# Q/K three-part split for tiles 1–7 moved to an eight-step pipeline, with a parts buffer per tile and regrouped store/load semaphores

A Trainium2 kernel in raw Bass, reviewed for correctness before it was run.

## The reference

~~~python
import numpy as np
import jax
import jax.numpy as jnp
def _softmax(x, axis=-1):
    return jax.nn.softmax(x, axis=axis)
def _gelu(x):
    return jax.nn.gelu(x, approximate=True)
def _silu(x):
    return jax.nn.silu(x)
def _sigmoid(x):
    return jax.nn.sigmoid(x)
def _layernorm(x, axis=-1, eps=1e-05):
    m = jnp.mean(x, axis=axis, keepdims=True)
    v = jnp.var(x, axis=axis, keepdims=True)
    return (x - m) / jnp.sqrt(v + eps)
def _scatter_add(tgt, idx, src, axis=0):
    return tgt.at[idx].add(src)
def _segment_sum(src, seg, n):
    return jax.ops.segment_sum(src, seg, n)
kernel_name = 'mk_xattn_ffn_d1_seqx_r8_8a0d96'
def setup_inputs(seed: int=0):
    np.random.seed(seed)
    _w = jnp.asarray
    def _rec_inputs():
        import jax
        import jax.numpy as jnp
        _rk = jax.random.key(seed)
        x = 7.22e-05 + 1 * jax.random.normal(jax.random.fold_in(_rk, 1), (16, 64, 256), jnp.float32)
        _lenS = 64 - jax.random.randint(jax.random.fold_in(_rk, 7), (16,), 0, max(1, 64 // 4) + 1, jnp.int32)
        _lenS2 = 64 - jax.random.randint(jax.random.fold_in(_rk, 8), (16,), 0, max(1, 64 // 4) + 1, jnp.int32)
        _ctx_2048P = jax.random.normal(jax.random.fold_in(_rk, 11), (16, 16, 256), jnp.float32)
        _ctx_2048c = jax.random.dirichlet(jax.random.fold_in(_rk, 511), 0.3 * jnp.ones((16,), jnp.float32), (16, 64))
        _ctx_2048t = jnp.einsum('bsk,bkd->bsd', _ctx_2048c, _ctx_2048P)
        _ctx_2048t = _ctx_2048t * jax.lax.rsqrt(jnp.mean(jnp.square(_ctx_2048t)) + 1e-12) * 0.953939
        ctx_2048 = 4.13588e-05 + 0.999923 * (_ctx_2048t + 0.3 * jax.random.normal(jax.random.fold_in(_rk, 611), (16, 64, 256), jnp.float32))
        return (x, ctx_2048)
    x, ctx_2048 = _rec_inputs()
    def _L0_xattn_setup():
        import jax, jax.numpy as jnp
        import numpy as np
        N_HEAD = 8
        key = jax.random.key(seed)
        k1, k2, k3 = jax.random.split(key, 3)
        B, D, L = (4, 128, 256)
        q = jax.random.normal(k1, (B, D, L), dtype=jnp.float32)
        k = jax.random.normal(k2, (B, D, L), dtype=jnp.float32)
        v = jax.random.normal(k3, (B, D, L), dtype=jnp.float32)
        gamma = jnp.ones((), dtype=jnp.float32)
        return {'q': q, 'k': k, 'v': v, 'gamma': gamma}
    _L0_xattn_all = _L0_xattn_setup()
    _L0_xattn_in = {k: v for k, v in _L0_xattn_all.items() if k in ('gamma',)}
    del _L0_xattn_all
    def _L0_ffn_setup():
        import jax, jax.numpy as jnp
        import numpy as np
        EPS = 1e-05
        RMS_EPS = 1e-06
        def activation_quant(x, num_bits=8):
            qn = -2 ** (num_bits - 1)
            qp = 2 ** (num_bits - 1) - 1
            xf = x.astype(jnp.float32)
            s = qp / jnp.clip(jnp.max(jnp.abs(xf), axis=-1, keepdims=True), EPS, None)
            return (jnp.clip(jnp.round(xf * s), qn, qp) / s).astype(x.dtype)
        def weight_quant(w):
            wf = w.astype(jnp.float32)
            s = 1.0 / jnp.clip(jnp.mean(jnp.abs(wf)), EPS, None)
            return (jnp.clip(jnp.round(wf * s), -1.0, 1.0) / s).astype(w.dtype)
        def bit_linear(x, w):
            qx = x + jax.lax.stop_gradient(activation_quant(x) - x)
            qw = w + jax.lax.stop_gradient(weight_quant(w) - w)
            return jnp.einsum('bsh,oh->bso', qx, qw)
        def rms_norm(x, weight, eps=RMS_EPS):
            xf = x.astype(jnp.float32)
            var = jnp.mean(xf * xf, axis=-1, keepdims=True)
            return weight * (xf * jax.lax.rsqrt(var + eps)).astype(x.dtype)
        key = jax.random.key(seed)
        k1, k2, k3, k4 = jax.random.split(key, 4)
        B, S, H, I = (2, 256, 256, 1024)
        scale = 1.0 / np.sqrt(H)
        return {'x': jax.random.normal(k1, (B, S, H), dtype=jnp.float32), 'w_gate': jax.random.normal(k2, (I, H), dtype=jnp.float32) * scale, 'w_up': jax.random.normal(k3, (I, H), dtype=jnp.float32) * scale, 'w_down': jax.random.normal(k4, (H, I), dtype=jnp.float32) * (1.0 / np.sqrt(I)), 'ln_weight': jnp.ones((I,), dtype=jnp.float32)}
    _L0_ffn_all = _L0_ffn_setup()
    _L0_ffn_in = {k: v for k, v in _L0_ffn_all.items() if k in ('w_gate', 'w_up', 'w_down', 'ln_weight')}
    del _L0_ffn_all
    return {'x': x, 'ctx_2048': ctx_2048, 'L0_xattn_gamma': _L0_xattn_in['gamma'], 'L0_ffn_w_gate': _L0_ffn_in['w_gate'], 'L0_ffn_w_up': _L0_ffn_in['w_up'], 'L0_ffn_w_down': _L0_ffn_in['w_down'], 'L0_ffn_ln_weight': _L0_ffn_in['ln_weight']}
def reference(x, ctx_2048, L0_xattn_gamma, L0_ffn_w_gate, L0_ffn_w_up, L0_ffn_w_down, L0_ffn_ln_weight):
    import jax
    import jax.numpy as jnp
    def _L0_xattn_ref(q, k, v, gamma):
        import jax, jax.numpy as jnp
        import numpy as np
        N_HEAD = 8
        B, Dq, Lq = q.shape
        Dv, Lk = (v.shape[-2], v.shape[-1])
        h = N_HEAD
        dq = Dq // h
        dv = Dv // h
        qh = q.reshape(B, h, dq, Lq)
        kh = k.reshape(B, h, dq, Lk)
        vh = v.reshape(B, h, dv, Lk)
        scale = 1.0 / jnp.sqrt(jnp.asarray(dq, dtype=q.dtype))
        qk = jnp.einsum('bhdq,bhdl->bhql', qh, kh) * scale
        sm = jax.nn.softmax(qk, axis=-1)
        ret = jnp.einsum('bhql,bhdl->bhdq', sm, vh)
        ret = ret.reshape(B, Dv, Lq)
        return gamma * ret
    def _L0_ffn_ref(x, w_gate, w_up, w_down, ln_weight):
        import jax, jax.numpy as jnp
        import numpy as np
        EPS = 1e-05
        RMS_EPS = 1e-06
        def activation_quant(x, num_bits=8):
            qn = -2 ** (num_bits - 1)
            qp = 2 ** (num_bits - 1) - 1
            xf = x.astype(jnp.float32)
            s = qp / jnp.clip(jnp.max(jnp.abs(xf), axis=-1, keepdims=True), EPS, None)
            return (jnp.clip(jnp.round(xf * s), qn, qp) / s).astype(x.dtype)
        def weight_quant(w):
            wf = w.astype(jnp.float32)
            s = 1.0 / jnp.clip(jnp.mean(jnp.abs(wf)), EPS, None)
            return (jnp.clip(jnp.round(wf * s), -1.0, 1.0) / s).astype(w.dtype)
        def bit_linear(x, w):
            qx = x + jax.lax.stop_gradient(activation_quant(x) - x)
            qw = w + jax.lax.stop_gradient(weight_quant(w) - w)
            return jnp.einsum('bsh,oh->bso', qx, qw)
        def rms_norm(x, weight, eps=RMS_EPS):
            xf = x.astype(jnp.float32)
            var = jnp.mean(xf * xf, axis=-1, keepdims=True)
            return weight * (xf * jax.lax.rsqrt(var + eps)).astype(x.dtype)
        h = jax.nn.silu(bit_linear(x, w_gate)) * bit_linear(x, w_up)
        h = rms_norm(h, ln_weight)
        return bit_linear(h, w_down)
    x = x + _L0_xattn_ref(_layernorm(x, axis=-1), ctx_2048, ctx_2048, L0_xattn_gamma)
    x = x + _L0_ffn_ref(_layernorm(x, axis=-1), L0_ffn_w_gate, L0_ffn_w_up, L0_ffn_w_down, L0_ffn_ln_weight)
    return x
_drawn_inputs = setup_inputs
def setup_inputs(seed=0):
    import zlib
    import numpy as np
    out = dict(_drawn_inputs(seed))
    spreads = {'L0_ffn_ln_weight': (1.0, 0.2)}
    factors = {}
    for name, (base, spread) in spreads.items():
        noise = np.random.default_rng([zlib.crc32(name.encode()), seed]).standard_normal(out[name].shape)
        drawn = base * np.exp(spread * noise) if base else spread * noise
        out[name] = jnp.asarray(drawn.astype(out[name].dtype))
    for name, factor in factors.items():
        out[name] = (out[name] * factor).astype(out[name].dtype)
    return out
~~~

## The kernel before

This version passed the check below.

Parts that the change does not touch are left out, as marked.

~~~python
from contextlib import ExitStack
import concourse.bass as bass
from concourse import mybir
ALU = mybir.AluOpType
ACT = mybir.ActivationFunctionType
AX = mybir.AxisListType
F32 = mybir.dt.float32
BF16 = mybir.dt.bfloat16
P = 128
B, D, L = 16, 64, 256
HEADS = 8
DH = D // HEADS
ROWS = B * D
T = ROWS // P
BH = P // DH
HALF = BH // 2
HID = 1024
PARTS = 3
REP = DH * PARTS
STACK = REP * PARTS
STACK_M = STACK + PARTS
A_BANKS = 3
MBUF = 4
QT, LT, KC = L // P, L // P, L // P
IC = HID // P
NBUF = 3
LAG = 14
RING = 8
GROUP = 4
SCALE = float(DH) ** -0.5
EPS = 1e-5
RMS_EPS = 1e-6
QP = 127.0
ROUND = 12582912.0
N_W = float(HID * L)
DMA = 16
PE_CTX, PE_M, PE_OTR, PE_RET, PE_ATR = 15, 21, 64, 70, 82
PE_G0, PE_G1, PE_HTR0, PE_HTR1, PE_DOWN = 86, 88, 105, 108, 113
ACT_QK1, ACT_QK2, ACT_CTX, ACT_M, ACT_O, ACT_AQ, ACT_AT = -43, -37, 16, 20, 62, 79, 82
ACT_T0, ACT_T1, ACT_SQ, ACT_HQ, ACT_H0, ACT_H1 = 86, 87, 93, 101, 107, 108
DVE_DEN, DVE_NORM, DVE_X1, DVE_LN, DVE_AGGR, DVE_XN, DVE_AMAX = 64, 66, 69, 69, 70, 73, 73
DVE_GU0, DVE_H0, DVE_GU1, DVE_H1, DVE_HMAX, DVE_OUT = 88, 88, 89, 90, 95, 113
POOL_XHAT, POOL_QK1, POOL_QK3, POOL_M, POOL_RSTD = -41, -38, -33, 21, 71
POOL_A, POOL_HW0, POOL_HW1, POOL_CR, POOL_H = 77, 97, 100, 100, 101
SP_STORE, SP_LOAD, SP_OUT = -38, -27, 119
ACT_WS, WS_STEP, PE_W, DVE_W, POOL_WQ, DVE_WQ, WQ_STEP = 40, 4, 51, 51, 52, 54, 5
PE_WB, WB_STEP, WB_LAG = 56, 2, 0
BANK_CTX, BANK_M, BANK_OTR, BANK_RET, BANK_ATR, BANK_HTR0, BANK_HTR1, BANK_DOWN, BANK_W = 1, 1, 0, 0, 1, 0, 1, 0, 0
FIRST = -BH
PV_LAG = 2
PERIOD = 2 * BH
LAST = (PERIOD * (T - 1) + SP_OUT) // 2 + 2
N = BH * T
def tile_at(m, r):
    u, rest = divmod(m - r, PERIOD)
    return u if rest == 0 and 0 <= u < T else None
def half_at(m, r):
    k, rest = divmod(m - r, PERIOD // 2)
    return k if rest == 0 and 0 <= k < 2 * T else None
def unit(n):
    t, i = divmod(n, BH)
    return t, i, HALF * (i // HALF) + 2 * (i % GROUP) + (i % HALF) // GROUP
def build(nc, x, ctx_in, gamma, w_gate, w_up, w_down, ln_weight, out):
    q_scratch = nc.dram_tensor("q_scratch", (T, DH, PARTS, BH, L), BF16, kind="Internal").ap()
    k_scratch = nc.dram_tensor("k_scratch", (T, DH, PARTS, BH, L), BF16, kind="Internal").ap()
    x_rows = x.rearrange("(g b) d l -> g (b d) l", g=T)
    ctx_rows = ctx_in.rearrange("(g b) d l -> g (b d) l", g=T)
    out_rows = out.rearrange("(g b) d l -> g (b d) l", g=T)
    with ExitStack() as ctx:
        def sb(name, shape, dt=F32):
            return ctx.enter_context(nc.sbuf_tensor(name, shape, dt))
        def ps(name):
            return ctx.enter_context(nc.psum_tensor(name, [P, 512], F32))
        def sem(name):
            return ctx.enter_context(nc.semaphore(name))
        x_sb = sb("x_sb", [P, T, L])
        c_sb = sb("c_sb", [P, T, L])
        w_sb = sb("w_sb", [P, 3, HID * L // P])
        lnw = sb("lnw", [P, HID])
        gam = sb("gam", [P, 1])
        ident = sb("ident", [P, P])
        ident_b = sb("ident_b", [P, P], BF16)
        ones = sb("ones", [P, P])
        neg_half = sb("neg_half", [P, T])
        minus_one = sb("minus_one", [P, 1])
        stats = sb("stats", [P, T, 6])
        mv = sb("mv", [P, T, 2])
        rstd = sb("rstd", [P, T])
        shift = sb("shift", [P, T - 1])
        xhat = sb("xhat", [P, 2, L])
        rest = sb("rest", [P, 2, L])
        q_parts = sb("q_parts", [P, 2, PARTS, L], BF16)
        k_parts = sb("k_parts", [P, 2, PARTS, L], BF16)
        q_stack = sb("q_stack", [STACK_M, NBUF, BH, L], BF16)
        k_stack = sb("k_stack", [STACK_M, NBUF, BH, L], BF16)
        one_rows = sb("one_rows", [PARTS, L], BF16)
        mneg = sb("mneg", [P, MBUF, HALF * QT])
        mrest = sb("mrest", [P, HALF * QT])
        m_parts = sb("m_parts", [P, 2, PARTS, HALF * QT], BF16)
        mt = sb("mt", [PARTS * HALF * QT, 2, P], BF16)
        probs = sb("probs", [P, RING, LT * L])
        vt = sb("vt", [P, 2, LT, BH // 2, 2, 4 * DH])
        o_sb = sb("o_sb", [P, 2 * L])
        rden = sb("rden", [P, 2, QT, HALF])
        on = sb("on", [P, QT, 2, HALF, DH])
        x1 = sb("x1", [P, 2, L])
        stats2 = sb("stats2", [P, 6])
        mv2 = sb("mv2", [P, 2])
# ... lines 109 to 149 left out
        s_x = [sem(f"x_loaded{i}") for i in range(2)]
        s_c = [sem(f"ctx_loaded{i}") for i in range(3)]
        s_w = [sem(f"w_loaded{i}") for i in range(3)]
        s_lnw = sem("lnw_loaded")
        s_rows = sem("rows_of_ones_made")
        s_ident = sem("ident_made")
        s_const = sem("const_made")
        s_vt0 = sem("vt_cleared")
        s_xvar = sem("x_variance")
        s_rstd = sem("x_rstd")
        s_xhat = sem("xhat_made")
        s_p1 = sem("first_part")
        s_r1 = sem("first_rest")
        s_p2 = sem("second_part")
        s_p3 = sem("third_part")
        s_qst = [sem(f"q_stored{i}") for i in range(2)]
        s_kst = [[sem(f"k_part{c}_stored{i}") for i in range(2)] for c in range(PARTS)]
        s_ones = [sem(f"ones_loaded{i}") for i in range(NBUF)]
        s_stack = [sem(f"stack_loaded{i}") for i in range(NBUF)]
        s_first = sem("first_stack_half_loaded")
        s_a = sem("a_scores")
        s_red = sem("row_max")
        s_ms = sem("max_split")
        s_mt = sem("max_transposed")
        s_mtsb = sem("max_rows_copied")
        s_mrow = [sem(f"max_rows_loaded{i}") for i in range(2)]
        s_b = sem("b_scores")
        s_exp = sem("exps")
        s_pv = sem("outputs_summed")
        s_ctr = sem("ctx_transposed")
        s_vt = sem("vt_ready")
        s_oev = sem("o_copied")
# ... lines 182 to 215 left out
        s_ws = sem("w_abs_sums")
        s_wt = sem("w_totals")
        s_wm = sem("w_means")
        s_wr = sem("w_rounded")
        s_wq = sem("w_limited")
        s_wtr = sem("w_transposed")
        s_wT = sem("wT_act")
        s_wTd = sem("wT_dve")
        s_dve = sem("dve_chain")
        s_pool = sem("pool_chain")
        block = ctx.enter_context(nc.Block())
        def gate_up(u, c):
            return (psA[0], psA[1]) if (u, c) == (T - 1, 1) else (psG, psU)
        WB = {PE_WB + WB_STEP * k: k for k in range(12)}
        def store(eng, t, k, c):
            src, dst, done = ((k_parts, k_scratch, s_kst[c]), (q_parts, q_scratch, s_qst))[k]
            eng.dma_start(dst[t, :, c].rearrange("d b l -> b d l"), src[:, t % 2, c, :]).then_inc(done[t % 2], DMA)
        def first_rest(eng, t, k):
            eng.wait_ge(s_p1, 2 * t + k + 1)
            eng.tensor_tensor(rest[:, k, :], (c_sb[:, t, :], xhat[:, t % 2, :])[k], (k_parts, q_parts)[k][:, t % 2, 0, :],
                              ALU.subtract).then_inc(s_r1, 1)
        def third_part(eng, t, k):
            if t >= 2:
                eng.wait_ge((s_kst[2], s_qst)[k][t % 2], (DMA, PARTS * DMA)[k] * (t // 2))
            eng.wait_ge(s_p2, 2 * t + k + 1)
            part = (k_parts, q_parts)[k]
            eng.tensor_tensor(part[:, t % 2, 2, :], rest[:, k, :], part[:, t % 2, 1, :], ALU.subtract).then_inc(s_p3, 1)
        def weigh(eng, u, c):
            eng.wait_ge(s_h, 2 * u + c + 1)
            if u:
                eng.wait_ge(s_hq, u)
            else:
                eng.wait_ge(s_lnw, 2 * DMA)
            half = slice(c * 512, (c + 1) * 512)
            eng.tensor_tensor(hw[:, half], h[:, half], lnw[:, half], ALU.mult).then_inc(s_hw, 1)
        def load_k(eng, t, units, done):
            for c in range(PARTS):
                eng.wait_ge(s_kst[c][t % 2], DMA * (t // 2 + 1))
                row = k_scratch[t, :, c, units].rearrange("d b l -> d (b l)")
                eng.dma_start(k_stack[REP * c:REP * (c + 1), t % NBUF, units].rearrange("p b l -> p (b l)"),
                              row.unsqueeze(1).to_broadcast([DH, PARTS, row.shape[1]])).then_inc(done, DMA)
        def load_q(eng, t, units, done):
            eng.wait_ge(s_qst[t % 2], PARTS * DMA * (t // 2 + 1))
            rows = q_scratch[t, :, :, units].rearrange("d c b l -> (d c) (b l)")
            for c in range(PARTS):
                eng.dma_start(q_stack[REP * c:REP * (c + 1), t % NBUF, units].rearrange("p b l -> p (b l)"),
                              rows).then_inc(done, DMA)
        def load_ones(eng, t):
            eng.dma_start(k_stack[STACK:STACK_M, t],
                          one_rows[:, :].unsqueeze(1).to_broadcast([PARTS, BH, L])).then_inc(s_ones[t], DMA)
        @block.sync
        def _(sp):
            sp.dma_start(c_sb[:, 0, :], ctx_rows[0]).then_inc(s_c[0], DMA)
            sp.dma_start(x_sb[:, 0, :], x_rows[0]).then_inc(s_x[0], DMA)
            sp.dma_start(c_sb[:, 1, :], ctx_rows[1]).then_inc(s_c[1], DMA)
            sp.dma_start(x_sb[:, 1:T, :], x_rows[1:T].rearrange("g p l -> p g l")).then_inc(s_x[1], DMA)
            for c in range(PARTS):
                sp.wait_ge((s_p1, s_p2, s_p3)[c], 2)
                store(sp, 0, 1, c)
            load_q(sp, 0, slice(0, HALF), s_first)
            load_k(sp, 0, slice(HALF, BH), s_stack[0])
            load_q(sp, 0, slice(HALF, BH), s_stack[0])
            sp.wait_ge(s_rows, 1)
            load_ones(sp, 0)
            for m in range(2 * FIRST, 2 * LAST):
                t = tile_at(m, SP_STORE)
                if t:
                    for c in range(PARTS):
                        for k in range(2):
                            sp.wait_ge((s_p1, s_p2, s_p3)[c], 2 * t + k + 1)
                            store(sp, t, k, c)
                t = tile_at(m, SP_LOAD)
                if t:
                    if t >= NBUF:
                        sp.wait_ge(s_b, BH * (t - NBUF + 1))
                    load_k(sp, t, slice(0, BH), s_stack[t % NBUF])
                    load_q(sp, t, slice(0, BH), s_stack[t % NBUF])
                    if t < NBUF:
                        load_ones(sp, t)
                k = half_at(m, ACT_M)
                if k is not None:
                    t, half = divmod(k, 2)
                    sp.wait_ge(s_mtsb, k + 1)
                    sp.dma_start(q_stack[STACK:STACK_M, t % NBUF, half * HALF:(half + 1) * HALF, :]
                                 .rearrange("c b (q l) -> c (b q) l", q=QT), mt[:, k % 2, :]).then_inc(s_mrow[half], DMA)
                u = tile_at(m, SP_OUT)
                if u is not None:
                    sp.wait_ge(s_out, u + 1)
                    sp.dma_start(out_rows[u], y_sb[:, u % 2, :]).then_inc(s_st[u % 2], DMA)
            for i in range(2):
                sp.wait_ge(s_st[i], DMA * (T // 2))
        @block.tensor
        def _(pe):
            read = {}
            def take(bank, reader, count):
                if bank in read:
                    pe.wait_ge(*read[bank])
                read[bank] = (reader, count)
            def keep_clock(count):
                for _ in range(count):
                    pe.matmul(psB[0][:, :], aT[:, 0, :], wgT[:, 0, 0, 0:512], start=True, stop=True)
            pe.wait_ge(s_ident, 2)
            for m in range(2 * FIRST, 2 * LAST):
                n, after = divmod(m, 2)
                if not after and 0 <= n < N:
                    t, i, bh = unit(n)
                    if n == 0:
                        pe.wait_ge(s_first, 2 * PARTS * DMA)
                    if n == HALF or (t and i == 0):
                        pe.wait_ge(s_stack[t % NBUF], 2 * PARTS * DMA * (t // NBUF + 1))
                    if n >= A_BANKS:
                        pe.wait_ge(s_red, n - A_BANKS + 1)
                    for qt in range(QT):
                        mm = pe.matmul(psA[n % A_BANKS][:, qt * L:(qt + 1) * L],
                                       q_stack[0:STACK, t % NBUF, bh, qt * P:(qt + 1) * P],
                                       k_stack[0:STACK, t % NBUF, bh, :], start=True, stop=True)
                    mm.then_inc(s_a, 1)
                b = n - LAG
                if after and 0 <= b < N:
                    t, i, bh = unit(b)
                    if i % HALF == 0:
                        pe.wait_ge(s_mrow[i // HALF], DMA * (t + 1))
                    if b < NBUF * BH and i == 0:
                        pe.wait_ge(s_ones[t], DMA)
                    if b >= 2:
                        pe.wait_ge(s_exp, b - 1)
                    for lt in range(LT):
                        mm = pe.matmul(psB[b % 2][:, lt * L:(lt + 1) * L],
                                       k_stack[:, t % NBUF, bh, lt * P:(lt + 1) * P],
                                       q_stack[:, t % NBUF, bh, :], start=True, stop=True)
                    mm.then_inc(s_b, 1)
                g = (n - LAG - PV_LAG) // GROUP
                if after and (n - LAG - PV_LAG) % GROUP == GROUP - 1 and 0 <= g < N // GROUP:
                    t, i = divmod(g, BH // GROUP)
                    half, par = divmod(i, 2)
                    pe.wait_ge(s_exp, GROUP * (g + 1))
                    if i == 0:
# ... lines 353 to 355 left out
                    for lt in range(LT):
                        for j in range(GROUP):
                            mm = pe.matmul(psO[32 * j:32 * (j + 1), half * L:(half + 1) * L],
                                           vt[:, t % 2, lt, half * GROUP + j, par, :],
                                           probs[:, (GROUP * g + j) % RING, lt * L:(lt + 1) * L],
                                           start=(par == 0 and lt == 0), stop=(par == 1 and lt == LT - 1))
                    mm.then_inc(s_pv, 1)
                t = tile_at(m, PE_CTX)
                if t is not None:
                    take(BANK_CTX, s_vt, 2 * (t + 1))
                    pe.wait_ge(s_c[min(t, 2)], DMA)
                    for lt in range(LT):
                        mm = pe.transpose(banks[BANK_CTX][:, lt * P:(lt + 1) * P], c_sb[:, t, lt * P:(lt + 1) * P], ident[:, :])
                    mm.then_inc(s_ctr, 1)
                k = half_at(m, PE_M)
                if k is not None:
                    take(BANK_M, s_mtsb, k + 1)
                    pe.wait_ge(s_ms, k + 1)
                    pe.transpose(banks[BANK_M][0:PARTS * HALF * QT, 0:P // 2].bitcast(BF16),
                                 m_parts[:, k % 2].rearrange("p c n -> p (c n)"), ident_b[:, :]).then_inc(s_mt, 1)
                if m == PE_W:
# ... lines 377 to 379 left out
                if m in WB:
                    k = WB[m]
                    bank = banks[k % 2]
                    take(k % 2, (s_wT, s_wTd)[k % 2], k // 2 + 1)
                    w, r = divmod(k, 4)
                    pe.wait_ge(s_wq, w + 1)
                    for j in range(4):
                        if w < 2:
                            cc, kc = divmod(r, 2)
                            src = w_sb[:, w, (4 * cc + j) * L + kc * P:(4 * cc + j) * L + (kc + 1) * P]
                        else:
                            ic, hc = 2 * r + j // 2, j % 2
                            src = w_sb[:, w, hc * HID + ic * P:hc * HID + (ic + 1) * P]
                        mm = pe.transpose(bank[:, j * P:(j + 1) * P], src, ident[:, :])
                    mm.then_inc(s_wtr, 1)
                u = tile_at(m, PE_OTR)
# ... lines 396 to 416 left out
                for c, r in ((0, PE_G0), (1, PE_G1)):
                    u = tile_at(m, r)
                    if u is not None:
# ... lines 420 to 423 left out
                        if (u, c) == (T - 1, 1):
                            pe.wait_ge(s_red, N)
                        for w, bank, done, reader in ((0, gate_up(u, c)[0], s_g, s_gu), (1, gate_up(u, c)[1], s_u, s_h)):
                            if (u, c) != (T - 1, 1):
                                take(w, reader, 2 * u + c + 1)
                            for kc in range(KC):
                                mm = pe.matmul(bank[:, :], aT[:, kc, :], wgT[:, w, kc, c * 512:(c + 1) * 512],
                                               start=(kc == 0), stop=(kc == KC - 1))
                            mm.then_inc(done, 1)
                        if (u, c) == (T - 1, 1):
                            keep_clock(4)
# ... lines 435 to 440 left out
                for c, r in ((0, PE_HTR0), (1, PE_HTR1)):
                    u = tile_at(m, r)
                    if u is not None:
                        last = (u, c) == (T - 1, 0)
                        pe.wait_ge(*((s_hq, u + 1) if not last else (s_hq_last, 1)))
                        bank = banks[(BANK_HTR0, BANK_HTR1)[c]]
                        take((BANK_HTR0, BANK_HTR1)[c], *((s_hT, min(2 * u + c + 1, 2 * T - 1)) if not last else (s_hT_last, 1)))
                        for j in range(4):
                            ic = 4 * c + j
# ... lines 450 to 452 left out
                if u is not None:
                    take(BANK_DOWN, s_out, u + 1)
                    for ic in range(IC):
                        if ic == 0 and u == T - 1:
                            pe.wait_ge(s_hT_last, 1)
                        elif ic % (IC // 2) == 0:
                            pe.wait_ge(s_hT, min(2 * u + ic // 4 + 1, 2 * T - 1))
                        mm = pe.matmul(banks[BANK_DOWN][:, 0:L], hT[:, ic, :], wdT[:, ic, :], start=(ic == 0), stop=(ic == IC - 1))
                    mm.then_inc(s_y, 1)
        @block.scalar
        def _(act):
            act.wait_ge(s_c[0], DMA)
            act.activation(k_parts[:, 0, 0, :], c_sb[:, 0, :], ACT.Copy).then_inc(s_p1, 1)
            act.wait_ge(s_p1, 1)
            store(act, 0, 0, 0)
            act.wait_ge(s_r1, 1)
            act.activation(k_parts[:, 0, 1, :], rest[:, 0, :], ACT.Copy).then_inc(s_p2, 1)
            act.wait_ge(s_p2, 1)
            store(act, 0, 0, 1)
            act.wait_ge(s_xhat, 1)
            act.activation(q_parts[:, 0, 0, :], xhat[:, 0, :], ACT.Copy).then_inc(s_p1, 1)
            act.wait_ge(s_p3, 1)
            store(act, 0, 0, 2)
            act.wait_ge(s_r1, 2)
            act.activation(q_parts[:, 0, 1, :], rest[:, 1, :], ACT.Copy).then_inc(s_p2, 1)
            act.wait_ge(s_p3, 2)
            load_k(act, 0, slice(0, HALF), s_first)
            for m in range(2 * FIRST, 2 * LAST):
                n, after = divmod(m, 2)
                b = n - LAG
                if after and 0 <= b < N:
                    act.wait_ge(s_b, b + 1)
                    if b >= RING:
                        act.wait_ge(s_pv, (b - RING) // GROUP + 1)
                    act.activation(probs[:, b % RING, :], psB[b % 2][:, :], ACT.Exp, scale=SCALE).then_inc(s_exp, 1)
                t = tile_at(m, ACT_QK1)
                if t:
                    if t >= 2:
                        act.wait_ge(s_kst[0][t % 2], DMA * (t // 2))
                        act.wait_ge(s_qst[t % 2], PARTS * DMA * (t // 2))
                    act.wait_ge(s_c[min(t, 2)], DMA)
                    act.activation(k_parts[:, t % 2, 0, :], c_sb[:, t, :], ACT.Copy).then_inc(s_p1, 1)
                    act.wait_ge(s_xhat, t + 1)
                    act.activation(q_parts[:, t % 2, 0, :], xhat[:, t % 2, :], ACT.Copy).then_inc(s_p1, 1)
                t = tile_at(m, ACT_QK2)
                if t:
                    if t >= 2:
                        act.wait_ge(s_kst[1][t % 2], DMA * (t // 2))
                    for k in range(2):
                        act.wait_ge(s_r1, 2 * t + k + 1)
                        act.activation((k_parts, q_parts)[k][:, t % 2, 1, :], rest[:, k, :], ACT.Copy).then_inc(s_p2, 1)
                    if t == 1:
                        act.dma_start(c_sb[:, 2:T, :], ctx_rows[2:T].rearrange("g p l -> p g l")).then_inc(s_c[2], DMA)
                        for k, w in enumerate((w_gate, w_up, w_down)):
                            act.dma_start(w_sb[:, k, :].rearrange("p (c n) -> p c n", c=w.shape[0] // P),
                                          w.rearrange("(c p) n -> p c n", p=P)).then_inc(s_w[k], DMA)
                        act.dma_start(lnw[:, :], ln_weight.partition_broadcast(P)).then_inc(s_lnw, DMA)
                        act.dma_start(gam[:, :], gamma.partition_broadcast(P)).then_inc(s_lnw, DMA)
                k, off = divmod(m - ACT_WS, WS_STEP)
                if off == 0 and 0 <= k < 3:
                    act.wait_ge(s_w[k], DMA)
                    act.activation(unused[:, :], w_sb[:, k, :], ACT.Abs,
                                   accum_out=wsum[:, k:k + 1]).then_inc(s_ws, 1)
                    act.wait_ge(s_ws, k + 1)
                k = half_at(m, ACT_M)
                if k is not None:
                    act.wait_ge(s_mt, k + 1)
                    if k >= 2:
                        act.wait_ge(s_mrow[k % 2], DMA * (k // 2))
                    act.activation(mt[:, k % 2, :], banks[BANK_M][0:PARTS * HALF * QT, 0:P // 2].bitcast(BF16),
                                   ACT.Copy).then_inc(s_mtsb, 1)
                u = tile_at(m, ACT_O)
                if u is not None:
                    act.wait_ge(s_pv, (BH // GROUP) * (u + 1))
                    if u:
                        act.wait_ge(s_otr, u)
                    act.activation(o_sb[:, :], psO[:, :], ACT.Copy).then_inc(s_oev, 1)
                if m - WB_LAG in WB and WB[m - WB_LAG] % 2 == 0:
                    k = WB[m - WB_LAG]
                    act.wait_ge(s_wtr, k + 1)
                    w, r = divmod(k, 4)
                    cc, kc = divmod(r, 2)
                    dst = wgT[:, w, kc, 512 * cc:512 * (cc + 1)] if w < 2 else wdT[:, 2 * r:2 * r + 2, :].rearrange("p a b -> p (a b)")
                    act.activation(dst, psG[:, :], ACT.Identity, bias=-ROUND).then_inc(s_wT, 1)
                u = tile_at(m, ACT_AQ)
                if u is not None:
                    act.wait_ge(s_asig, u + 1)
                    if u:
                        act.wait_ge(s_atr, u)
                    act.activation(aq[:, :], xn[:, :], ACT.Identity, bias=ROUND, scale=a_sig[:, 0:1]).then_inc(s_aq, 1)
                u = tile_at(m, ACT_AT)
                if u is not None:
                    act.wait_ge(s_atr, u + 1)
# ... lines 546 to 558 left out
                if u is not None:
                    if u:
                        act.wait_ge(s_cr, u)
                    if u < T - 1:
                        act.wait_ge(s_h, 2 * u + 2)
                        act.activation(unused[:, 0:HID], h[:, :], ACT.Square, accum_out=ssq[:, 0:1]).then_inc(s_ssq, 1)
                    else:
                        for c in range(2):
                            act.wait_ge(s_h, 2 * u + c + 1)
# ... lines 568 to 570 left out
                if u is not None:
                    act.wait_ge(s_hsig, u + 1)
                    if u:
                        act.wait_ge(s_htr, 2 * u)
                    first = 0 if u < T - 1 else HID // 2
                    act.activation(hq[:, first:HID], hw[:, first:HID], ACT.Identity, bias=ROUND,
                                   scale=h_sig[:, 0:1]).then_inc(s_hq, 1)
                for c, r, bank in ((0, ACT_H0, banks[BANK_HTR0]), (1, ACT_H1, banks[BANK_HTR1])):
                    u = tile_at(m, r)
                    if u is not None and (u, c) != (T - 1, 0):
                        act.wait_ge(s_htr, 2 * u + c + 1)
                        if u:
                            act.wait_ge(s_y, u)
                        act.activation(hT[:, 4 * c:4 * c + 4, :].rearrange("p a b -> p (a b)"), bank[:, :],
                                       ACT.Identity, bias=-ROUND).then_inc(s_hT, 1)
                t = tile_at(m, ACT_CTX)
                if t is not None:
                    act.wait_ge(s_ctr, t + 1)
                    act.wait_ge(s_vt0, 4)
                    if t >= 2:
                        act.wait_ge(s_pv, (BH // GROUP) * (t - 1))
                    src = banks[BANK_CTX][:, 0:LT * P].rearrange("p (a b i d) -> p a b i d", a=LT, i=2, d=DH)
                    for i in range(2):
                        act.activation(vt[:, t % 2, :, :, i, 2 * DH * i:2 * DH * i + DH], src[:, :, :, i, :],
                                       ACT.Copy).then_inc(s_vt, 1)
        @block.vector
        def _(dve):
            links = [0]
            def link(ins):
                links[0] += 1
                ins.then_inc(s_dve, 1)
# ... lines 602 to 606 left out
            dve.wait_ge(s_rstd, 1)
            dve.tensor_scalar(xhat[:, 0, :], x_sb[:, 0, :], mv[:, 0, 0:1], rstd[:, 0:1],
                              ALU.subtract, ALU.mult).then_inc(s_xhat, 1)
            third_part(dve, 0, 0)
            dve.wait_ge(s_xhat, 1)
            first_rest(dve, 0, 1)
            third_part(dve, 0, 1)
            for m in range(2 * FIRST, 2 * LAST):
                n, after = divmod(m, 2)
                if m == 2 * FIRST:
                    dve.wait_ge(s_x[1], DMA)
# ... lines 618 to 622 left out
                    st.then_inc(s_xvar, 1)
                if after and 0 <= n < N:
                    k = n // HALF
                    if n % HALF == 0 and k >= MBUF:
# ... lines 627 to 642 left out
                if m - WB_LAG in WB and WB[m - WB_LAG] % 2 == 1:
# ... lines 644 to 647 left out
                    dve.wait_ge(s_wtr, k + 1)
                    dve.tensor_scalar(dst, psU[:, :], ROUND, None, ALU.subtract).then_inc(s_wTd, 1)
                u = tile_at(m, DVE_DEN)
                if u is not None:
                    dve.wait_ge(s_otr, u + 1)
                    o = banks[BANK_OTR][:, :].rearrange("p (a q b d) -> p a q b d", a=2, q=QT, d=2 * DH)
                    if u:
                        dve.wait_ge(s_on, 2 * u)
                    dve.reciprocal(rden[:, :, :, :], o[:, :, :, :, DH]).then_inc(s_den, 1)
                u = tile_at(m, DVE_NORM)
                if u is not None:
# ... lines 659 to 686 left out
                if u is not None:
                    dve.wait_ge(s_rstd2, u + 1)
                    if u:
                        dve.wait_ge(s_aq, u)
                    dve.tensor_scalar(xn[:, :], x1[:, u % 2, :], mv2[:, 0:1], rstd2[:, 0:1], ALU.subtract,
                                      ALU.mult).then_inc(s_xn, 1)
                u = tile_at(m, DVE_AMAX)
# ... lines 694 to 721 left out
                if u is not None:
# ... lines 723 to 728 left out
                    if u == T - 1:
# ... lines 730 to 743 left out
                        dve.tensor_scalar(hT[:, 0:IC // 2, :].rearrange("p a b -> p (a b)"), banks[BANK_HTR0][:, :],
                                          ROUND, None, ALU.subtract).then_inc(s_hT_last, 1)
                u = tile_at(m, DVE_OUT)
                if u is not None:
# ... lines 748 to 754 left out
        def _(pool):
            links = [0]
            def link(ins):
                links[0] += 1
                ins.then_inc(s_pool, 1)
# ... lines 760 to 769 left out
            pool.wait_ge(s_const, 3)
            pool.wait_ge(s_xvar, 1)
            link(pool.tensor_scalar(rstd[:, 0:1], mv[:, 0, 1:2], 1.0, EPS, ALU.mult, ALU.add))
            pool.tensor_tensor(rstd[:, 0:1], rstd[:, 0:1], neg_half[:, 0:1], ALU.pow).then_inc(s_rstd, 1)
            pool.wait_ge(s_xvar, 2)
            link(pool.tensor_scalar(rstd[:, 1:T], mv[:, 1:T, 1], 1.0, EPS, ALU.mult, ALU.add))
            link(pool.tensor_tensor(rstd[:, 1:T], rstd[:, 1:T], neg_half[:, 1:T], ALU.pow))
            link(pool.tensor_tensor(shift[:, :], mv[:, 1:T, 0], rstd[:, 1:T], ALU.mult))
            link(pool.tensor_scalar(shift[:, :], shift[:, :], -1.0, 0.0, ALU.mult, ALU.add))
            link(pool.memset(vt[:, :, :, :, :, :], 0.0))
            for i in range(2):
                for b in range(2):
                    pool.memset(vt[:, b, :, :, i, 2 * DH * i + DH:2 * DH * i + DH + 1], 1.0).then_inc(s_vt0, 1)
            for m in range(2 * FIRST, 2 * LAST):
                n, after = divmod(m, 2)
                t = tile_at(m, POOL_XHAT)
                if t:
                    if t >= 2:
                        pool.wait_ge(s_p1, 2 * t - 2)
                    pool.tensor_scalar(xhat[:, t % 2, :], x_sb[:, t, :], rstd[:, t:t + 1], shift[:, t - 1:t],
                                       ALU.mult, ALU.add).then_inc(s_xhat, 1)
                    pool.wait_ge(s_xhat, t + 1)
                t = tile_at(m, POOL_QK1)
                if t:
                    for k in range(2):
                        if t == 1:
                            pool.wait_ge(s_p3, k + 1)
                        first_rest(pool, t, k)
                t = tile_at(m, POOL_QK3)
                if t:
                    for k in range(2):
                        third_part(pool, t, k)
                k, off = divmod(m - POOL_WQ, WQ_STEP)
                if off == 0 and 0 <= k < 3:
                    if k == 0:
                        pool.wait_ge(s_wm, 1)
                    pool.tensor_scalar(w_sb[:, k, :], w_sb[:, k, :], winv[:, k:k + 1], ROUND, ALU.mult,
                                       ALU.add).then_inc(s_wr, 1)
                k = half_at(m, POOL_M)
                if k is not None:
                    pool.wait_ge(s_red, HALF * (k + 1))
                    if k >= 2:
                        pool.wait_ge(s_mt, k - 1)
                    worst, part = mneg[:, k % MBUF, :], m_parts[:, k % 2]
                    link(pool.tensor_copy(part[:, 0, :], worst))
                    link(pool.tensor_tensor(mrest[:, :], worst, part[:, 0, :], ALU.subtract))
                    link(pool.tensor_copy(part[:, 1, :], mrest[:, :]))
                    pool.tensor_tensor(part[:, 2, :], mrest[:, :], part[:, 1, :], ALU.subtract).then_inc(s_ms, 1)
                u = tile_at(m, POOL_RSTD)
                if u is not None:
                    pool.wait_ge(s_var2, u + 1)
# ... lines 821 to 823 left out
                if u is not None:
                    if u < T - 1:
                        pool.wait_ge(s_amax, u + 1)
                        link(pool.tensor_scalar(a_inv[:, :], a_max[:, :], EPS, 1.0 / QP, ALU.max, ALU.mult))
                        if u:
                            pool.wait_ge(s_aq, u)
                        else:
                            pool.wait_ge(s_wm, 1)
                        pool.tensor_tensor(a_sig[:, :], a_inv[:, :], minus_one[:, 0:1], ALU.pow).then_inc(s_asig, 1)
                    else:
                        pool.wait_ge(s_asig, T)
                    if u:
# ... lines 836 to 843 left out
                for c, r in ((0, POOL_HW0), (1, POOL_HW1)):
                    u = tile_at(m, r)
                    if u is not None and 2 * u + c < 2 * T - 1:
                        weigh(pool, u, c)
                u = tile_at(m, POOL_CR)
# ... lines 849 to 857 left out
                u = tile_at(m, POOL_H)
                if u is not None and u < T - 1:
                    pool.wait_ge(s_hmax, u + 1)
                    pool.wait_ge(s_cr, u + 1)
# ... lines 862 to 868 left out
_INS = ["x", "ctx_2048", "L0_xattn_gamma", "L0_ffn_w_gate", "L0_ffn_w_up", "L0_ffn_w_down", "L0_ffn_ln_weight"]
def kernel(**inputs):
# ... lines 871 to 876 left out
    for name in _INS:
        a = _np.ascontiguousarray(inputs[name])
        arrays[f"in_{name}_dram"] = a
        args.append(nc.dram_tensor(f"in_{name}_dram", a.shape, _mybir.dt.from_np(a.dtype), kind="ExternalInput").ap())
    args.append(nc.dram_tensor("out_0_dram", (B, D, L), F32, kind="ExternalOutput").ap())
    build(nc, *args)
    r = _run(nc, [arrays], core_ids=[0])
    return r.results[0]["out_0_dram"]
~~~

## The change

The change takes the bf16 three-part splitting of context and normalised x off the 32-step tile period and runs it for tiles 1 to 7 every eight steps, early in the kernel. Every tile gets its own `q_parts` and `k_parts` slot and `rest` is double-buffered, so the waits on earlier stores disappear. From tile 1 on, the six stores of a tile report on one semaphore, which the later stack load waits for once. The context load is issued before the main loop, and the weight loads are spread over three chosen steps.

~~~diff
--- before.py
+++ after.py
@@ -35,15 +35,18 @@
 N_W = float(HID * L)
 DMA = 16
 PE_CTX, PE_M, PE_OTR, PE_RET, PE_ATR = 15, 21, 64, 70, 82
 PE_G0, PE_G1, PE_HTR0, PE_HTR1, PE_DOWN = 86, 88, 105, 108, 113
-ACT_QK1, ACT_QK2, ACT_CTX, ACT_M, ACT_O, ACT_AQ, ACT_AT = -43, -37, 16, 20, 62, 79, 82
+ACT_CTX, ACT_M, ACT_O, ACT_AQ, ACT_AT = 16, 20, 62, 79, 82
 ACT_T0, ACT_T1, ACT_SQ, ACT_HQ, ACT_H0, ACT_H1 = 86, 87, 93, 101, 107, 108
 DVE_DEN, DVE_NORM, DVE_X1, DVE_LN, DVE_AGGR, DVE_XN, DVE_AMAX = 64, 66, 69, 69, 70, 73, 73
 DVE_GU0, DVE_H0, DVE_GU1, DVE_H1, DVE_HMAX, DVE_OUT = 88, 88, 89, 90, 95, 113
-POOL_XHAT, POOL_QK1, POOL_QK3, POOL_M, POOL_RSTD = -41, -38, -33, 21, 71
+POOL_M, POOL_RSTD = 21, 71
 POOL_A, POOL_HW0, POOL_HW1, POOL_CR, POOL_H = 77, 97, 100, 100, 101
-SP_STORE, SP_LOAD, SP_OUT = -38, -27, 119
+SP_LOAD, SP_OUT = -27, 119
+QK_BASE, QK_STEP = -12, 8
+POOL_XHAT, ACT_QK1, POOL_QK1, ACT_QK2, POOL_QK3, SP_STORE = 0, 1, 8, 9, 16, 17
+ACT_W = (-2, 24, 30)
 ACT_WS, WS_STEP, PE_W, DVE_W, POOL_WQ, DVE_WQ, WQ_STEP = 40, 4, 51, 51, 52, 54, 5
 PE_WB, WB_STEP, WB_LAG = 56, 2, 0
 BANK_CTX, BANK_M, BANK_OTR, BANK_RET, BANK_ATR, BANK_HTR0, BANK_HTR1, BANK_DOWN, BANK_W = 1, 1, 0, 0, 1, 0, 1, 0, 0
 FIRST = -BH
@@ -53,8 +56,11 @@
 N = BH * T
 def tile_at(m, r):
     u, rest = divmod(m - r, PERIOD)
     return u if rest == 0 and 0 <= u < T else None
+def split_at(m, r):
+    u, rest = divmod(m - r - QK_BASE, QK_STEP)
+    return u + 1 if rest == 0 and 0 <= u < T - 1 else None
 def half_at(m, r):
     k, rest = divmod(m - r, PERIOD // 2)
     return k if rest == 0 and 0 <= k < 2 * T else None
 def unit(n):
@@ -87,11 +93,11 @@
         mv = sb("mv", [P, T, 2])
         rstd = sb("rstd", [P, T])
         shift = sb("shift", [P, T - 1])
         xhat = sb("xhat", [P, 2, L])
-        rest = sb("rest", [P, 2, L])
-        q_parts = sb("q_parts", [P, 2, PARTS, L], BF16)
-        k_parts = sb("k_parts", [P, 2, PARTS, L], BF16)
+        rest = sb("rest", [P, 2, 2, L])
+        q_parts = sb("q_parts", [P, T, PARTS, L], BF16)
+        k_parts = sb("k_parts", [P, T, PARTS, L], BF16)
         q_stack = sb("q_stack", [STACK_M, NBUF, BH, L], BF16)
         k_stack = sb("k_stack", [STACK_M, NBUF, BH, L], BF16)
         one_rows = sb("one_rows", [PARTS, L], BF16)
         mneg = sb("mneg", [P, MBUF, HALF * QT])
@@ -161,10 +167,11 @@
         s_p1 = sem("first_part")
         s_r1 = sem("first_rest")
         s_p2 = sem("second_part")
         s_p3 = sem("third_part")
-        s_qst = [sem(f"q_stored{i}") for i in range(2)]
-        s_kst = [[sem(f"k_part{c}_stored{i}") for i in range(2)] for c in range(PARTS)]
+        s_kst0 = [sem(f"k_part{c}_stored") for c in range(PARTS)]
+        s_qst0 = sem("q_stored")
+        s_parts = [sem(f"parts_stored{t}") for t in range(1, T)]
         s_ones = [sem(f"ones_loaded{i}") for i in range(NBUF)]
         s_stack = [sem(f"stack_loaded{i}") for i in range(NBUF)]
         s_first = sem("first_stack_half_loaded")
         s_a = sem("a_scores")
@@ -227,40 +234,35 @@
         def gate_up(u, c):
             return (psA[0], psA[1]) if (u, c) == (T - 1, 1) else (psG, psU)
         WB = {PE_WB + WB_STEP * k: k for k in range(12)}
         def store(eng, t, k, c):
-            src, dst, done = ((k_parts, k_scratch, s_kst[c]), (q_parts, q_scratch, s_qst))[k]
-            eng.dma_start(dst[t, :, c].rearrange("d b l -> b d l"), src[:, t % 2, c, :]).then_inc(done[t % 2], DMA)
+            src, dst = ((k_parts, k_scratch), (q_parts, q_scratch))[k]
+            done = s_parts[t - 1] if t else (s_kst0[c], s_qst0)[k]
+            eng.dma_start(dst[t, :, c].rearrange("d b l -> b d l"), src[:, t, c, :]).then_inc(done, DMA)
         def first_rest(eng, t, k):
             eng.wait_ge(s_p1, 2 * t + k + 1)
-            eng.tensor_tensor(rest[:, k, :], (c_sb[:, t, :], xhat[:, t % 2, :])[k], (k_parts, q_parts)[k][:, t % 2, 0, :],
-                              ALU.subtract).then_inc(s_r1, 1)
+            eng.tensor_tensor(rest[:, t % 2, k, :], (c_sb[:, t, :], xhat[:, t % 2, :])[k],
+                              (k_parts, q_parts)[k][:, t, 0, :], ALU.subtract).then_inc(s_r1, 1)
         def third_part(eng, t, k):
-            if t >= 2:
-                eng.wait_ge((s_kst[2], s_qst)[k][t % 2], (DMA, PARTS * DMA)[k] * (t // 2))
             eng.wait_ge(s_p2, 2 * t + k + 1)
             part = (k_parts, q_parts)[k]
-            eng.tensor_tensor(part[:, t % 2, 2, :], rest[:, k, :], part[:, t % 2, 1, :], ALU.subtract).then_inc(s_p3, 1)
+            eng.tensor_tensor(part[:, t, 2, :], rest[:, t % 2, k, :], part[:, t, 1, :], ALU.subtract).then_inc(s_p3, 1)
         def weigh(eng, u, c):
             eng.wait_ge(s_h, 2 * u + c + 1)
             if u:
                 eng.wait_ge(s_hq, u)
             else:
                 eng.wait_ge(s_lnw, 2 * DMA)
             half = slice(c * 512, (c + 1) * 512)
             eng.tensor_tensor(hw[:, half], h[:, half], lnw[:, half], ALU.mult).then_inc(s_hw, 1)
-        def load_k(eng, t, units, done):
-            for c in range(PARTS):
-                eng.wait_ge(s_kst[c][t % 2], DMA * (t // 2 + 1))
-                row = k_scratch[t, :, c, units].rearrange("d b l -> d (b l)")
-                eng.dma_start(k_stack[REP * c:REP * (c + 1), t % NBUF, units].rearrange("p b l -> p (b l)"),
-                              row.unsqueeze(1).to_broadcast([DH, PARTS, row.shape[1]])).then_inc(done, DMA)
-        def load_q(eng, t, units, done):
-            eng.wait_ge(s_qst[t % 2], PARTS * DMA * (t // 2 + 1))
+        def load_k(eng, t, c, units, done):
+            row = k_scratch[t, :, c, units].rearrange("d b l -> d (b l)")
+            eng.dma_start(k_stack[REP * c:REP * (c + 1), t % NBUF, units].rearrange("p b l -> p (b l)"),
+                          row.unsqueeze(1).to_broadcast([DH, PARTS, row.shape[1]])).then_inc(done, DMA)
+        def load_q(eng, t, c, units, done):
             rows = q_scratch[t, :, :, units].rearrange("d c b l -> (d c) (b l)")
-            for c in range(PARTS):
-                eng.dma_start(q_stack[REP * c:REP * (c + 1), t % NBUF, units].rearrange("p b l -> p (b l)"),
-                              rows).then_inc(done, DMA)
+            eng.dma_start(q_stack[REP * c:REP * (c + 1), t % NBUF, units].rearrange("p b l -> p (b l)"),
+                          rows).then_inc(done, DMA)
         def load_ones(eng, t):
             eng.dma_start(k_stack[STACK:STACK_M, t],
                           one_rows[:, :].unsqueeze(1).to_broadcast([PARTS, BH, L])).then_inc(s_ones[t], DMA)
         @block.sync
@@ -271,26 +273,34 @@
             sp.dma_start(x_sb[:, 1:T, :], x_rows[1:T].rearrange("g p l -> p g l")).then_inc(s_x[1], DMA)
             for c in range(PARTS):
                 sp.wait_ge((s_p1, s_p2, s_p3)[c], 2)
                 store(sp, 0, 1, c)
-            load_q(sp, 0, slice(0, HALF), s_first)
-            load_k(sp, 0, slice(HALF, BH), s_stack[0])
-            load_q(sp, 0, slice(HALF, BH), s_stack[0])
+            sp.wait_ge(s_qst0, PARTS * DMA)
+            for c in range(PARTS):
+                load_q(sp, 0, c, slice(0, HALF), s_first)
+            for c in range(PARTS):
+                sp.wait_ge(s_kst0[c], DMA)
+                load_k(sp, 0, c, slice(HALF, BH), s_stack[0])
+            for c in range(PARTS):
+                load_q(sp, 0, c, slice(HALF, BH), s_stack[0])
             sp.wait_ge(s_rows, 1)
             load_ones(sp, 0)
             for m in range(2 * FIRST, 2 * LAST):
-                t = tile_at(m, SP_STORE)
-                if t:
+                t = split_at(m, SP_STORE)
+                if t is not None:
                     for c in range(PARTS):
                         for k in range(2):
                             sp.wait_ge((s_p1, s_p2, s_p3)[c], 2 * t + k + 1)
                             store(sp, t, k, c)
                 t = tile_at(m, SP_LOAD)
                 if t:
                     if t >= NBUF:
                         sp.wait_ge(s_b, BH * (t - NBUF + 1))
-                    load_k(sp, t, slice(0, BH), s_stack[t % NBUF])
-                    load_q(sp, t, slice(0, BH), s_stack[t % NBUF])
+                    sp.wait_ge(s_parts[t - 1], 2 * PARTS * DMA)
+                    for c in range(PARTS):
+                        load_k(sp, t, c, slice(0, BH), s_stack[t % NBUF])
+                    for c in range(PARTS):
+                        load_q(sp, t, c, slice(0, BH), s_stack[t % NBUF])
                     if t < NBUF:
                         load_ones(sp, t)
                 k = half_at(m, ACT_M)
                 if k is not None:
@@ -465,48 +475,47 @@
             act.activation(k_parts[:, 0, 0, :], c_sb[:, 0, :], ACT.Copy).then_inc(s_p1, 1)
             act.wait_ge(s_p1, 1)
             store(act, 0, 0, 0)
             act.wait_ge(s_r1, 1)
-            act.activation(k_parts[:, 0, 1, :], rest[:, 0, :], ACT.Copy).then_inc(s_p2, 1)
+            act.activation(k_parts[:, 0, 1, :], rest[:, 0, 0, :], ACT.Copy).then_inc(s_p2, 1)
             act.wait_ge(s_p2, 1)
             store(act, 0, 0, 1)
             act.wait_ge(s_xhat, 1)
             act.activation(q_parts[:, 0, 0, :], xhat[:, 0, :], ACT.Copy).then_inc(s_p1, 1)
             act.wait_ge(s_p3, 1)
             store(act, 0, 0, 2)
             act.wait_ge(s_r1, 2)
-            act.activation(q_parts[:, 0, 1, :], rest[:, 1, :], ACT.Copy).then_inc(s_p2, 1)
+            act.activation(q_parts[:, 0, 1, :], rest[:, 0, 1, :], ACT.Copy).then_inc(s_p2, 1)
             act.wait_ge(s_p3, 2)
-            load_k(act, 0, slice(0, HALF), s_first)
+            for c in range(PARTS):
+                act.wait_ge(s_kst0[c], DMA)
+                load_k(act, 0, c, slice(0, HALF), s_first)
+            act.dma_start(c_sb[:, 2:T, :], ctx_rows[2:T].rearrange("g p l -> p g l")).then_inc(s_c[2], DMA)
             for m in range(2 * FIRST, 2 * LAST):
                 n, after = divmod(m, 2)
                 b = n - LAG
                 if after and 0 <= b < N:
                     act.wait_ge(s_b, b + 1)
                     if b >= RING:
                         act.wait_ge(s_pv, (b - RING) // GROUP + 1)
                     act.activation(probs[:, b % RING, :], psB[b % 2][:, :], ACT.Exp, scale=SCALE).then_inc(s_exp, 1)
-                t = tile_at(m, ACT_QK1)
-                if t:
-                    if t >= 2:
-                        act.wait_ge(s_kst[0][t % 2], DMA * (t // 2))
-                        act.wait_ge(s_qst[t % 2], PARTS * DMA * (t // 2))
+                t = split_at(m, ACT_QK1)
+                if t is not None:
                     act.wait_ge(s_c[min(t, 2)], DMA)
-                    act.activation(k_parts[:, t % 2, 0, :], c_sb[:, t, :], ACT.Copy).then_inc(s_p1, 1)
+                    act.activation(k_parts[:, t, 0, :], c_sb[:, t, :], ACT.Copy).then_inc(s_p1, 1)
                     act.wait_ge(s_xhat, t + 1)
-                    act.activation(q_parts[:, t % 2, 0, :], xhat[:, t % 2, :], ACT.Copy).then_inc(s_p1, 1)
-                t = tile_at(m, ACT_QK2)
-                if t:
-                    if t >= 2:
-                        act.wait_ge(s_kst[1][t % 2], DMA * (t // 2))
+                    act.activation(q_parts[:, t, 0, :], xhat[:, t % 2, :], ACT.Copy).then_inc(s_p1, 1)
+                t = split_at(m, ACT_QK2)
+                if t is not None:
                     for k in range(2):
                         act.wait_ge(s_r1, 2 * t + k + 1)
-                        act.activation((k_parts, q_parts)[k][:, t % 2, 1, :], rest[:, k, :], ACT.Copy).then_inc(s_p2, 1)
-                    if t == 1:
-                        act.dma_start(c_sb[:, 2:T, :], ctx_rows[2:T].rearrange("g p l -> p g l")).then_inc(s_c[2], DMA)
-                        for k, w in enumerate((w_gate, w_up, w_down)):
-                            act.dma_start(w_sb[:, k, :].rearrange("p (c n) -> p c n", c=w.shape[0] // P),
-                                          w.rearrange("(c p) n -> p c n", p=P)).then_inc(s_w[k], DMA)
+                        act.activation((k_parts, q_parts)[k][:, t, 1, :], rest[:, t % 2, k, :], ACT.Copy).then_inc(s_p2, 1)
+                if m in ACT_W:
+                    k = ACT_W.index(m)
+                    w = (w_gate, w_up, w_down)[k]
+                    act.dma_start(w_sb[:, k, :].rearrange("p (c n) -> p c n", c=w.shape[0] // P),
+                                  w.rearrange("(c p) n -> p c n", p=P)).then_inc(s_w[k], DMA)
+                    if k == 2:
                         act.dma_start(lnw[:, :], ln_weight.partition_broadcast(P)).then_inc(s_lnw, DMA)
                         act.dma_start(gam[:, :], gamma.partition_broadcast(P)).then_inc(s_lnw, DMA)
                 k, off = divmod(m - ACT_WS, WS_STEP)
                 if off == 0 and 0 <= k < 3:
@@ -781,25 +790,25 @@
                 for b in range(2):
                     pool.memset(vt[:, b, :, :, i, 2 * DH * i + DH:2 * DH * i + DH + 1], 1.0).then_inc(s_vt0, 1)
             for m in range(2 * FIRST, 2 * LAST):
                 n, after = divmod(m, 2)
-                t = tile_at(m, POOL_XHAT)
-                if t:
+                t = split_at(m, POOL_XHAT)
+                if t is not None:
                     if t >= 2:
                         pool.wait_ge(s_p1, 2 * t - 2)
                     pool.tensor_scalar(xhat[:, t % 2, :], x_sb[:, t, :], rstd[:, t:t + 1], shift[:, t - 1:t],
                                        ALU.mult, ALU.add).then_inc(s_xhat, 1)
                     pool.wait_ge(s_xhat, t + 1)
-                t = tile_at(m, POOL_QK1)
-                if t:
+                t = split_at(m, POOL_QK3)
+                if t is not None:
+                    for k in range(2):
+                        third_part(pool, t, k)
+                t = split_at(m, POOL_QK1)
+                if t is not None:
                     for k in range(2):
                         if t == 1:
                             pool.wait_ge(s_p3, k + 1)
                         first_rest(pool, t, k)
-                t = tile_at(m, POOL_QK3)
-                if t:
-                    for k in range(2):
-                        third_part(pool, t, k)
                 k, off = divmod(m - POOL_WQ, WQ_STEP)
                 if off == 0 and 0 <= k < 3:
                     if k == 0:
                         pool.wait_ge(s_wm, 1)
~~~

## The check

The check is the build for the chip, then a run in the instruction-level simulator with its race detector on. The run must end, and the outputs must be finite and agree with the reference within bounds. The ways it can end:

A. it passes
B. a data race: two accesses to the same memory (SBUF, PSUM or DRAM) that nothing orders, a PSUM bank conflict among them
C. a semaphore race: a wait that different increments can meet, or an increment or clear that is not ordered with a wait and can change what the wait sees
D. deadlock or hang: instructions wait on each other for ever, whether the build finds the cycle, the simulator stops, or the run times out
E. NaN or inf turns up in an output or on the way
F. wrong values: finite, but they differ from the reference by more than the check allows
G. a read of memory that was never written or still holds another tile's data, or an access out of bounds
H. the build refuses the kernel: no space, an operand or instruction that the hardware rules do not allow, or a check of the builder such as low-precision accumulation
I. the chip stops the program with an error

## The review, before the run

**Schedule.** `split_at` gives t = 1..7 at m = r − 12 + 8(t−1).
- XHAT(1) is at −12, ACT_QK1(1) at −11, POOL_QK1(1) at −4 and ACT_QK2(1) at −3.
- POOL_QK3(1) is at 4 and SP_STORE(1) at 5. The last store is at 53.
- All of these lie inside the loop range −32..345.

**Deadlock.** Each new wait points to a smaller m.
- Pool steps wait on ACT work seven steps earlier, and ACT waits on Pool work one step earlier.
- Load 1 and store 1 share m = 5, and the store comes first in the SP body.
- ACT at m = 20 waits for PE and Pool at m = 21. Pool work up to m = 21 needs ACT only up to m = 13, so there is no cycle.

**Semaphore counts.**
- Each `s_parts[t-1]` gets six DMAs, and the wait is `2 * PARTS * DMA`.
- `s_qst0` gets three DMAs and each `s_kst0[c]` gets one.
- `s_first` and `s_stack[0]` still get six each.
- `s_p1`, `s_r1`, `s_p2` and `s_p3` keep 2t+k+1. The handover from DVE to Pool is ordered through `s_xvar` ≥ 2.

**Parts and scratch.** Nothing is reused. Stores wait on the matching part, and from tile 1 on loads wait for all six stores. Dropping the old store waits is sound.

**`rest`.** `first_rest(t)` overwrites the slot of t−2.
- ACT's read is covered by the `s_p2` wait in `third_part(t-2)`.
- Pool's own read is followed by later completion waits before the overwrite.
- DVE's reads for tile 0 are covered by `s_p3`.

**`xhat`, the doubtful buffer.** It still has two slots, and the guard is only `pool.wait_ge(s_p1, 2 * t - 2)`. That wait proves ACT has copied xhat of t−2. The second reader is `first_rest(pool, t-2, 1)`.
- Before the change, Pool ran XHAT, QK1, QK3 for t−1 ahead of XHAT(t). The `s_p2` waits there required `s_r1`, so that read had finished.
- Now the Pool step j runs XHAT(j+1), QK3(j−1), QK1(j).
- At m = −4 Pool ends with `first_rest(1, 1)`, which reads `xhat[:, 1]` after `s_p1` ≥ 4.
- Pool's next instruction is XHAT(3) at m = 4. It writes `xhat[:, 1]` and waits for the same `s_p1` ≥ 4, which is already met.
- No wait shows that `s_r1` reached 4. Only Pool program order separates the read from the write.
- The pattern repeats for t = 4, 5 and 7. For t = 6 the linked POOL_M chain at m = 21 falls between them.
- The later `pool.wait_ge(s_xhat, t + 1)` comes after the overwrite and cannot help.

XHAT(2) against DVE's `first_rest(0, 1)` is safe. DVE passes `s_p2` ≥ 2, hence `s_r1` ≥ 2, before its second `s_xvar` increment, which Pool waits for.

**Does same-engine order count?** The existing code suggests it does not.
- ACT waits on `s_ws` after every Abs write to the throwaway tile `unused`.
- DVE appears to wait on its own `s_on` before rewriting `rden`.
- Pool links its chained operations.

The Trainium skill's GPSIMD Engine Reference says that consecutive Pool instructions are not a barrier between cores. Here each core touches its own partitions, so the values would probably be right. A detector that accepts only semaphore order would still report the pair. If it exempts a write after a read on one engine, the version passes.

**Space.** The change adds about 20 KiB per partition. The visible buffers total roughly 158 kB. The hidden ones probably add under 50 kB if the transposed integer weights are bf16. That should fit the roughly 208 KiB that the Trainium skill's SBUF page gives as usable, with a modest margin.

**Numerics and reads.** The arithmetic is unchanged, and all indices stay within the new shapes. The c_sb, w_sb and lnw loads are issued before their waits.

Least trust: the two-slot `xhat` reuse on Pool.

A 0.40, B 0.50, C 0.02, D 0.02, E 0.00, F 0.01, G 0.01, H 0.04, I 0.00

Forecast: B

## The result

The version failed with a data race.

~~~text
RaceCondition: Single-core race (core 0)
WRITE(xhat) without proper synchronization with prior op READ(xhat) which is Pool instruction #27, but this WRITE is only synchronized with Pool instructions through #25.
Prior Instruction I-3455 :  PL TensorTensor wait:S[first_part]>=4 out=[dt.float32@rest_set+768:[[1024, 128], [1, 256]]] in=[dt.float32@xhat_set+256:[[512, 128], [1, 256]], dt.bfloat16@q_parts_set+768:[[6144, 128], [1, 256]]] op=AluOpType.subtract  update:S[first_rest]++1
Current Instruction I-3457 :  PL TensorScalarPtr wait:S[first_part]>=4 out=[dt.float32@xhat_set+256:[[512, 128], [1, 256]]] in=[dt.float32@x_sb_set+768:[[2048, 128], [1, 256]], dt.float32@rstd_set+3:[[8, 128], [1, 1]], dt.float32@shift_set+2:[[7, 128], [1, 1]]] op0=AluOpType.mult reverse0=False op1=AluOpType.add reverse1=False apply_transpose=False is_tensor_scalar_addr=False is_scalar_tensor_tensor=False is_tensor_tensor_scan=False negate_second_output=False  update:S[xhat_made]++1
~~~

## The repair

A later version passed the same check. Against the failing version:

~~~diff
--- before.py
+++ after.py
@@ -789,30 +789,31 @@
             for i in range(2):
                 for b in range(2):
                     pool.memset(vt[:, b, :, :, i, 2 * DH * i + DH:2 * DH * i + DH + 1], 1.0).then_inc(s_vt0, 1)
             for m in range(2 * FIRST, 2 * LAST):
                 n, after = divmod(m, 2)
                 t = split_at(m, POOL_XHAT)
                 if t is not None:
                     if t >= 2:
                         pool.wait_ge(s_p1, 2 * t - 2)
+                        pool.wait_ge(s_r1, 2 * t - 2)
                     pool.tensor_scalar(xhat[:, t % 2, :], x_sb[:, t, :], rstd[:, t:t + 1], shift[:, t - 1:t],
                                        ALU.mult, ALU.add).then_inc(s_xhat, 1)
                     pool.wait_ge(s_xhat, t + 1)
                 t = split_at(m, POOL_QK3)
                 if t is not None:
                     for k in range(2):
                         third_part(pool, t, k)
                 t = split_at(m, POOL_QK1)
                 if t is not None:
                     for k in range(2):
-                        if t == 1:
-                            pool.wait_ge(s_p3, k + 1)
+                        if t >= 2:
+                            pool.wait_ge(s_p3, 2 * t + k - 3)
                         first_rest(pool, t, k)
                 k, off = divmod(m - POOL_WQ, WQ_STEP)
                 if off == 0 and 0 <= k < 3:
                     if k == 0:
                         pool.wait_ge(s_wm, 1)
                     pool.tensor_scalar(w_sb[:, k, :], w_sb[:, k, :], winv[:, k:k + 1], ROUND, ALU.mult,
                                        ALU.add).then_inc(s_wr, 1)
                 k = half_at(m, POOL_M)
                 if k is not None:
~~~

## Which parts matter

Each of these was run through the same check:

- only the part of the repair at lines 798 to 798 (from `pool.tensor_scalar(xhat[:, t % 2, :], x_sb[:, t, :], rstd[:, t:t + 1],`) of the failing version: passed the check
- only the part of the repair at lines 808 to 809 (from `if t == 1:`) of the failing version: failed with a data race, as before

## Why

**The pair in the message.** Both instructions are on Pool, and both touch slot 1 of `xhat`.

- The read writes `rest_set+768`. A row of `rest` is 2·2·256 = 1024 elements, so 768 = 512 + 256 means `t % 2 = 1`, `k = 1`. Its other input, `q_parts_set+768`, is one tile of 3·256, so t = 1. This is `first_rest(pool, 1, 1)`.
- The write reads `x_sb_set+768` (3·256), `rstd_set+3` and `shift_set+2`. This is the `xhat` write for t = 3, which lands in slot 3 % 2 = 1.

**How they come together.** With `QK_BASE, QK_STEP = -12, 8`, Pool at m = −4 runs the `xhat` write for t = 2, then `first_rest(1, 0)` and `first_rest(1, 1)`. At m = 4 its first work is the `xhat` write for t = 3.

The only guard on that write is `pool.wait_ge(s_p1, 2 * t - 2)`, here `s_p1` ≥ 4. The read itself waited for the same value, as both lines of the message show (`wait:S[first_part]>=4`). The count says that ScalarE has copied tile 1's `xhat`. It says nothing about the second reader, the subtract, which reports on `s_r1`.

Pool's latest wait on its own work is `pool.wait_ge(s_xhat, t + 1)` after the t = 2 write. If semaphore waits are not numbered, that write is #25 and the two `first_rest` instructions are #26 and #27. This fits "only synchronized with Pool instructions through #25".

**Why the earlier version was ordered.** There, `third_part(t-2)` and all of tile t−1 ran before the `xhat` write for t. `third_part` waits on `s_p2`, and ScalarE raises `s_p2` only after waiting on `s_r1`. So the subtract had been proved finished.

The new schedule puts the `xhat` write for t and `third_part(t-2)` in the same step, with the write first. The wait that carried the proof now comes one block too late.

By the same count, t = 4, 5 and 7 have the same gap. For t = 6 the POOL_M work at m = 21 lies between; part of that chain's code is left out. The run stopped at t = 3 and shows none of the others.

**The repair.** `pool.wait_ge(s_r1, 2 * t - 2)` before the `xhat` write removes the fault, and alone it passed the check. Tiles 0 to t−2 make 2(t−1) increments of `s_r1`, so the wait is met exactly when the last `first_rest(t-2)` is done. For t ≥ 3 Pool issues those instructions one step earlier, and for t = 2 VectorE issues them before its main loop, so the wait cannot block for ever. It is a real ordering of the read before the write, not a way round the detector.

The change to `s_p3` in the QK1 block has nothing to do with this race. Alone it failed as before, because it acts before `first_rest`, after the `xhat` write has been issued.

It states directly what guards the `rest` slot, `third_part(t-2)` before `first_rest(t)`. That pair was already ordered:

- For t ≥ 3, `third_part(t-1)` in the same step waits on `s_p2`, which depends on `first_rest(t-1)`. Pool issued that after `third_part(t-2)`.
- For t = 2, the old `if t == 1:` wait had already seen both VectorE third parts.

Running the QK3 block ahead of the `xhat` write should also restore the order for t ≥ 3 (not run).

**Not settled.** No run shows a wrong number. The failing run ended at the race, before any comparison of outputs.

## On a chip

Probably only the checker objects. The Trainium skill's GPSIMD Engine Reference says that each core serves its own 16 partitions of every instruction and starts the next one when it has finished its share, and here the read and the write of a partition fall to the same core. No chip run of this pair is shown.

## The review in hindsight

The review was right, down to the buffer and the trip. The deciding step was to ask for a second reader of `xhat` after seeing that `pool.wait_ge(s_p1, 2 * t - 2)` "proves ACT has copied xhat of t−2". It then listed Pool's order per step as "XHAT(j+1), QK3(j−1), QK1(j)". The tool named exactly its pair: `first_rest(1, 1)` against the write for t = 3, both waiting for `s_p1` ≥ 4.

The 0.40 left on A came from an open question, whether the detector accepts program order for a write after a read on one engine. The review's printed examples leave that open: the `unused` tile is a write after a write, the increments of `s_on` are left out, and the linked chains mostly carry a result forward. The run settles it: program order on Pool was not accepted.

Its finding that `rest` is safe agrees with the runs: the repair of the `xhat` wait alone passed without the new `s_p3` wait. That run is not a separate test of `rest`, because the added `s_r1` wait also helps to order that slot.

## What to carry to other kernels

When stages are moved to a tighter or reordered schedule, list every reader of each reused slot and find the wait that proves each one finished; a guard that counts one reader does not by itself cover another. A proof may have come from a wait in a neighbouring stage, so check that this wait still comes before the overwrite. In this check, program order on Pool does not order a write after an earlier read: the write needs a semaphore wait that covers the reading instruction, or an explicit drain between the two.
